# A change to a kernel

A Trainium2 kernel in raw Bass. Each change is traced through the code before it is run; then its result is given, and at the end why.

## The inputs

From the reference program:

~~~python
kernel_name = 'mk_decoder_preln_d1_seqx_r4_23ee3c'
~~~

The reference program's inputs, by name, type and shape:

~~~text
x: float32 [4, 512, 512]
ctx_512: float32 [4, 512, 128]
L0_attn_weight_qkv: float32 [3072, 512]
L0_attn_weight_proj: float32 [512, 2048]
L0_ffn_gate_w: float32 [8, 512]
L0_ffn_w1: float32 [8, 352, 512]
L0_ffn_w2: float32 [8, 352, 512]
L0_ffn_w3: float32 [8, 512, 352]
L0_ffn_sw1: float32 [704, 512]
L0_ffn_sw2: float32 [704, 512]
L0_ffn_sw3: float32 [512, 704]
~~~

## The kernel

This version passes the check below. Parts that the changes do not touch are left out, as marked.

~~~python
from collections import namedtuple
from contextlib import ExitStack
import concourse.bass as bass
from concourse import mybir
P = 128
ALU = mybir.AluOpType
ACT = mybir.ActivationFunctionType
AX_X = mybir.AxisListType.X
F32 = mybir.dt.float32
F32R = mybir.dt.float32r
BF16 = mybir.dt.bfloat16
BATCH, SEQ, HID = 4, 512, 512
TOK_TILES = SEQ // P
TILES = BATCH * TOK_TILES
KC = HID // P
GROUPS, QPG, D = 4, 4, 128
NPROJ = QPG + 2
# ... lines 18 to 21 left out
PROJ_ORDER = [QPG, QPG + 1, 0, 1, 2, 3]
UNITS = QPG * TOK_TILES
N_HEAD = BATCH * QPG
# ... lines 25 to 27 left out
for batch, steps in ((2, [(0, s) for s in (0, 2, 4, 6, 8, 10, 11, 12, 13, 14, 15)]),
                     (3, [(1, s) for s in (0, 1, 6, 8, 9, 10, 11, 12, 13, 14)] + [(2, 1)])):
    tiles = [batch * TOK_TILES + t for t in range(TOK_TILES)]
    for at, ops in zip(steps, [[("stats", tiles[0])], [("stats", tiles[1])], [("stats", tiles[2])],
# ... lines 32 to 34 left out
        LATE_TILES[at] = ops
class Count:
    def __init__(self, sem, start=0):
        self.sem, self.start, self.n = sem, start, 0
    def mark(self, ins):
        ins.then_inc(self.sem, 1)
        self.n += 1
        return self.start + self.n
    def seal(self, eng, ins):
        eng.wait_ge(self.sem, self.mark(ins))
def side_work(b, first, last):
    plan = {1: ["q3"], 7: ["k"], 9: ["v"], 11: ["q0"], 13: ["q1"], 15: ["vt", "q2"]}
# ... lines 47 to 53 stand in the diff
FIRST_TURNS = [("k", 0), ("q", 0), ("q", 1), ("m", 0)]
S_FIRST = 30
# ... lines 56 to 73 stand in the diff
            if b == 0 and s in SPLIT_OUT:
                ops.append(("split_out", SPLIT_OUT.index(s)))
            if b == BATCH - 1 and 2 <= s < 2 + NPROJ and not last:
                ops.append(("split_in", s - 2))
            ops += [("chain", c, b if (c, s) == ("q3", 1) else (b + 1) % BATCH) for c in plan.get(s, []) if c[0] != "y"]
            ops += [("out", int(c[1]), b if s > UNITS else b - 1) for c in plan.get(s, []) if c[0] == "y"]
            ops += LATE_TILES.get((b, s), []) if first else []
            ops += START_CHAINS.get((b, s), []) if last else []
            if s <= UNITS + 1 and done % TOK_TILES == 0 and (done >= TOK_TILES or not first):
                ops.append(("pv", done // TOK_TILES - 1))
            if s <= UNITS and (done >= 0 or not first):
                ops.append(("turn", done))
            ops += START_END.get((b, s), []) if last else []
    return ops
PROLOGUE = [(0, ()), (1, ()), (2, ()), (3, range(4, EARLY_TILES)), (4, ())]
N_PRE = len(PROLOGUE)
def is_chain(op):
    return op[0] in ("out", "xt") or (op[0] == "chain" and op[1] != "vt")
def is_turn(op):
    return op[0] == "turn" or (op[0] == "chain" and op[1] == "vt")
FIRST, MIDDLE, LAST = (True, False), (False, False), (False, True)
# ... lines 95 to 100 stand in the diff
def walk(place):
    c, t, k = (TOK_TILES - N_LATE, 1, 0) if place == FIRST else (0, 0, 0)
    for op in STEPS[place]:
        yield op, c, t, k
        c += is_chain(op)
        t += is_turn(op)
        k += is_chain(op) and op[0] == "chain"
def chains_done(g, c):
    return N_PRE - TOK_TILES + N_LATE + N_CHAIN * g + c + 1
def turns_done(g, t):
    return N_TURN * g + t + 1
def lows_of(g, k):
    return N_PRE - 1 + (NPROJ - 1) * (BATCH * g + k // NPROJ) + k % NPROJ - (k % NPROJ > 2)
def head_ready(g, b, h):
    return lows_of(g, NPROJ * b + 1 if h == QPG - 1 else NPROJ * (b - 1) + 4 + h)
def last_use(piece):
    return next(c for op, c, t, k in walk(MIDDLE) if op[0] == "chain" and op[2] == BATCH - 1 and is_chain(op)
# ... lines 118 to 120 left out
def columns(piece):
    p = PROJ_ORDER[piece]
    return slice(p * P, (p + 1) * P)
def unit_of(u):
    return u // UNITS % BATCH, u // TOK_TILES % QPG, u % TOK_TILES
def products(pe, dst, pairs):
    for n, (lhs, rhs) in enumerate(pairs):
        last = pe.matmul(dst, lhs, rhs, start=(n == 0), stop=(n == len(pairs) - 1))
    return last
# ... lines 130 to 137 left out
def gather_moments(eng, count, st, first, n, s_var):
    tiles = slice(first, first + n)
    eng.wait_ge(count.sem, count.start + count.n)
    count.mark(eng.memset(st["nt"][:, tiles], 0.0))
    for t in range(first, first + n):
        ready = count.mark(eng.bn_aggr(st["mv"][:, t, :], st["stats"][:, t, :]))
    eng.wait_ge(count.sem, ready)
    eng.tensor_scalar(st["ve"][:, tiles], st["mv"][:, tiles, 1], EPS, None, ALU.add).then_inc(s_var, 1)
def roots(eng, count, st, first, n, s_pow, pow_value):
    tiles = slice(first, first + n)
# ... lines 148 to 151 left out
    count.seal(eng, eng.tensor_scalar(nt, nt, -0.5, 1.5, ALU.mult, ALU.add))
    count.seal(eng, eng.tensor_tensor(rstd, rstd, nt, ALU.mult))
KV, XG, XD = 8, 4, 16
# ... lines 155 to 159 left out
S_UNITS = XG * TOK_TILES
# ... lines 161 to 166 left out
    if k == 4 and m % KV == 1 and m + KV < ITEMS:
        return [("k", m // KV + 1)]
    if k == 6 and m >= 2:
        return [("o", m - 2)]
    return []
def cross_steps(m):
    ops = []
    for k in range(8):
        at = S_FIRST + S_UNITS * m + 2 * k
        units = [("s", n) for n in (at, at + 1) if n < S_UNITS * ITEMS]
        ops += units[0:1]
# ... lines 178 to 183 stand in the diff
        ops.append(("end", k))
    return ops
X_TURNS = FIRST_TURNS + [op[1:] for item in range(ITEMS + 2) for op in cross_steps(item) if op[0] == "t"]
def taken(kind, n):
    return sum(what != "o" for what, _ in X_TURNS[:X_TURNS.index((kind, n)) + 1])
def score_of(u):
    return u // 8 * 2 + u % 2, u % 8 // 2
def block_of(n):
    return n // 8 * 2 + n % 2, n // 2 % TOK_TILES, n ^ 1
def half_of(h, rows):
    return slice(h % 2 * SLOT, h % 2 * SLOT + rows)
# ... lines 195 to 201 left out
TOP = 2
N_ROUTED = (TOP * BATCH * SEQ - EXPERTS) // P + EXPERTS
# ... lines 204 to 209 left out
THRESHOLDS = BATCH * SEQ // BIG
# ... lines 211 to 215 left out
RING = 3
# ... lines 217 to 221 left out
def ffn_steps():
# ... lines 223 to 226 left out
    for s in range(N_SLOT):
        for _ in range(2 if COLUMN[s] < N_BIG else 1):
            steps.append(Step(x, 2 + s, x, True, True))
# ... lines 230 to 237 left out
LOAD_LAST = [max(i for i, s in enumerate(FFN) if s.load == n) for n in range(N_LOAD)]
# ... lines 239 to 247 left out
def taken_by(n, vector):
    return sum((routed(m) is None) == vector for m in range(n + 1))
# ... lines 250 to 255 left out
TURNS = [("g", 0), ("x", 0)] + [("g", t) for t in range(1, EARLY_LOGITS)]
# ... lines 257 to 263 left out
def mixed_before(i):
    plan = {4: 4, 5: 8, 6: 13, 7: 18, 8: 23, 9: 28}
    return plan.get(i - TAIL_AT, 0) if i < N_FFN else TOP * TILES
def build(nc, x, ctx_in, w_qkv_t, w_proj_t, gate_t, w1_t, w2_t, w3_t, kinds, out):
# ... lines 268 to 273 left out
    w_v = w_qkv_t.rearrange("(c p) (g n) -> g p c n", p=P, g=GROUPS)
    wo_v = w_proj_t.rearrange("(g h p) n -> g p h n", p=P, g=GROUPS)
    with ExitStack() as whole:
# ... lines 277 to 280 left out
        ps = whole.enter_context(nc.psum_tensor("ps", [P, 8, 512], F32))
        res = keep("res", [P, TILES, HID])
# ... lines 283 to 311 left out
        s_g = sem("s_g")
# ... lines 313 to 315 left out
        s_res = sem("s_res")
        S_BANK, T_BANK, O_BANK, G_BANK = 0, 2, 4, 6
# ... lines 318 to 335 left out
        s_xmax = sem("s_xmax")
# ... lines 337 to 372 left out
        s_si = sem("s_si")
        s_hd = sem("s_hd")
        s_ht = sem("s_ht")
        s_hh = sem("s_hh")
        s_hl = sem("s_hl")
        s_y = sem("s_y")
        s_ya = sem("s_ya")
        s_yd = sem("s_yd")
        s_ys = [sem(f"s_ys{n}") for n in range(Y_RING)]
        s_back = [sem(f"s_back{n}") for n in range(8)]
        s_mix = sem("s_mix")
# ... lines 384 to 389 stand in the diff
            return pa.enter_context(nc.sbuf_tensor(name, shape, dt))
        xh = sba("xh", [P, KC, BATCH * SEQ], F32R)
        with ExitStack() as come:
            staged = come.enter_context(nc.sbuf_tensor("staged", [P, KC, BATCH * SEQ], F32))
        xl = sba("xl", [P, KC, BATCH * SEQ], F32R)
        wh = sba("wh", [P, KC, NPROJ * P], F32R)
        woh = sba("woh", [P, QPG, HID], F32R)
        with ExitStack() as come:
            w_raw = come.enter_context(nc.sbuf_tensor("w_raw", [P, KC, NPROJ * P], F32))
            wo_raw = come.enter_context(nc.sbuf_tensor("wo_raw", [P, QPG, HID], F32))
        wl = sba("wl", [P, KC, NPROJ * P], F32R)
        wol = sba("wol", [P, QPG, HID], F32R)
        qh = sba("qh", [P, QPG, SEQ], F32R)
        ql = sba("ql", [P, QPG, SEQ], F32R)
        kh = sba("kh", [P, 2, SEQ], F32R)
        kl = sba("kl", [P, 2, SEQ], F32R)
        v_t = sba("v_t", [P, SEQ])
# ... lines 407 to 412 left out
        ah = sba("ah", [P, QPG, SEQ], F32R)
        al = sba("al", [P, QPG, SEQ], F32R)
        mask = sba("mask", [P, SEQ])
# ... lines 416 to 420 left out
        def sbb(name, shape, dt=F32):
            return pb.enter_context(nc.sbuf_tensor(name, shape, dt))
        xn = sbb("xn", [P, TOK_TILES, HID])
        ctx_s = sbb("ctx_s", [P, TOK_TILES, KV * XD])
        ctx_p = sbb("ctx_p", [P, TOK_TILES, KV * XD])
        vx = sbb("vx", [P, 2, KV, TOK_TILES, VW])
        k_raw = sbb("k_raw", [P, SEQ])
        k_hi = sbb("k_hi", [P, SEQ])
        k_lo = sbb("k_lo", [P, SEQ])
        q_raw = sbb("q_raw", [P, SEQ])
        q_hi = sbb("q_hi", [P, SEQ])
        q_lo = sbb("q_lo", [P, SEQ])
        xmax = sbb("xmax", [P, 2, 2, 2, TOK_TILES])
        xm = sbb("xm", [P, 2, 2, 2, 2 * TOK_TILES])
        m_t = sbb("m_t", [P, 2, P])
        k3 = sbb("k3", [P, KV, SEQ])
        q3 = sbb("q3", [P, 4, 2, SEQ])
        o_t = sbb("o_t", [P, 2, SEQ])
        xp = sbb("xp", [P, 2, XG, TOK_TILES, SEQ])
        xrec = sbb("xrec", [P, TOK_TILES * XG])
        xo = sbb("xo", [P, 2, TOK_TILES * XG, XD])
        pb.close()
        pc = ExitStack()
        def sbc(name, shape, dt=F32):
            return pc.enter_context(nc.sbuf_tensor(name, shape, dt))
        def block_of_weights(n):
            w12h, w3h = sbc(f"w12h{n}", [P, KC, 2, WIDE], F32R), sbc(f"w3h{n}", [P, WC, HID], F32R)
            with ExitStack() as come:
                w12_raw = come.enter_context(nc.sbuf_tensor(f"w12_raw{n}", [P, KC, 2, WIDE], F32))
                w3_raw = come.enter_context(nc.sbuf_tensor(f"w3_raw{n}", [P, WC, HID], F32))
            w12l, w3l = sbc(f"w12l{n}", [P, KC, 2, WIDE], F32R), sbc(f"w3l{n}", [P, WC, HID], F32R)
            return w12_raw, w3_raw, w12h, w12l, w3h, w3l
        pd = ExitStack()
        fn_all = pd.enter_context(nc.sbuf_tensor("fn_all", [P, TILES, HID], F32))
        pd.close()
# ... lines 456 to 475 left out
        place = sbc("place", [P, TOP, TILES], mybir.dt.int32)
# ... lines 477 to 506 left out
        k_way = nc.dram_tensor("k_way", (2, X_PART, KV, SEQ), F32).ap()
        q_way = nc.dram_tensor("q_way", (2, X_PART, 2 * XG, SEQ), F32).ap()
        m_way = nc.dram_tensor("m_way", (2, 2, 2, 2, SEQ), F32).ap()
        block = whole.enter_context(nc.Block())
        @block.sync
        def _(sp):
            for b in range(BATCH):
                sp.dma_start(res[:, b * TOK_TILES:(b + 1) * TOK_TILES, :], x_v[b]).then_inc(s_x[b], 16)
# ... lines 515 to 518 left out
            for g in range(GROUPS - 1):
                for n in range(NPROJ):
                    sp.wait_ge(s_g, chains_done(g, last_use(n)))
                    sp.dma_start(w_raw[:, :, columns(n)], w_v[g + 1][:, :, columns(n)]).then_inc(s_wp[n], 16)
                sp.wait_ge(s_g, chains_done(g + 1, TOK_TILES))
                sp.dma_start(wo_raw[:, :, :], wo_v[g + 1]).then_inc(s_wo, 16)
            sp.wait_ge(s_q, N_QKV * GROUPS)
# ... lines 526 to 548 left out
            def take_keys(b, part):
                kvs = slice(part * KV // 2, (part + 1) * KV // 2)
# ... lines 551 to 556 left out
            def take_queries(m):
# ... lines 558 to 560 left out
                for side in range(2):
                    at = m % 2 * XG + side
                    sp.dma_start(q3[side * SLOT:side * SLOT + X_PART, m % 4, :, :],
                                 q_way[m // 2 % 2, :, at:at + 3:2, :]).then_inc(s_xq3[m % 4], 16)
# ... lines 565 to 576 left out
            for side in range(2):
                sp.dma_start(k3[side * SLOT + X_PART:side * SLOT + X_ROWS, :, :],
                             q3[0:2, 0, 0:1, :].to_broadcast([2, KV, SEQ])).then_inc(s_one, 16)
# ... lines 580 to 590 left out
            def load_piece(which, load):
# ... lines 592 to 597 left out
                if load >= RING:
                    last = LOAD_LAST[load - RING]
                    if which < 2:
                        sp.wait_ge((s_h1, s_h2)[which], last + 1)
                    else:
                        sp.wait_ge(s_y, last + 1)
# ... lines 604 to 674 left out
            for b in range(2):
                sp.wait_ge(s_mix, TOP * TOK_TILES * (b + 1))
                sp.dma_start(out_v[b], res[:, b * TOK_TILES:(b + 1) * TOK_TILES, :]).then_inc(s_out, 16)
            for t in range(2 * TOK_TILES, TILES, 2):
                sp.wait_ge(s_yd, t + 2)
                sp.wait_ge(s_mix, TOP * (t + 2))
                sp.dma_start(out_v[t // TOK_TILES][:, t % TOK_TILES:t % TOK_TILES + 2, :], res[:, t:t + 2, :])\
# ... lines 682 to 684 left out
        def _(pool):
# ... lines 686 to 692 left out
            pool.affine_select(out=mask[:, SEQ - P:], in_=mask[:, SEQ - P:], compare_op=ALU.is_ge, fill=MASKED, base=0,
                               pattern=[[-1, P]], channel_multiplier=1).then_inc(s_cst, 1)
            def power(b, value):
                tiles = slice(b * TOK_TILES, (b + 1) * TOK_TILES)
# ... lines 697 to 701 left out
            pool.wait_ge(s_q, N_QKV * GROUPS)
            one = ones[:, :]
            pool.tensor_tensor(q3[0:2, 0, 0, :].bitcast(F32R), one[0:2].to_broadcast([2, SEQ]), one[0:2].to_broadcast([2, SEQ]), ALU.mult)\
                .then_inc(s_pc, 1)
            def both_parts(raw, hi, lo, s_hi, s_lo, n):
                pool.tensor_tensor(hi[:, :].bitcast(F32R), raw[:, :], one.to_broadcast([P, SEQ]), ALU.mult).then_inc(s_hi, 1)
# ... lines 708 to 742 left out
            def split_maxima(m):
                pool.wait_ge(s_xmax, S_UNITS * (m + 1))
# ... lines 745 to 752 left out
            def add_result(n):
                pool.wait_ge(s_od, n + 1)
                at = n % KV * XG * XD
                dst = res[:, :, :].rearrange("p (b t) c -> p b t c", b=BATCH)[:, n // KV, :, at:at + XG * XD]
                pool.tensor_tensor(dst, xo[:, n % 2].rearrange("p (t h) d -> p t (h d)", t=TOK_TILES), dst, ALU.add)\
# ... lines 758 to 765 left out
            def cross(m):
                b, kv = m // KV, m % KV
                if m == KV:
                    pool.wait_ge(s_res, GROUPS * TILES + 1)
# ... lines 770 to 788 left out
            def power_next(b):
                tiles = slice(0, TOK_TILES)
# ... lines 791 to 810 left out
            pool.tensor_scalar(rev[:, :], numbers, -1.0, float(EXPERTS), ALU.mult, ALU.add).then_inc(s_num, 1)
            pool.tensor_scalar(back[:, :], number[:, 0:N_SMALL], -1.0, float(N_SMALL - 1), ALU.mult, ALU.add)\
                .then_inc(s_num, 1)
            for k in range(2):
                pool.tensor_scalar(full[:, k, :], number[:, 0:THRESHOLDS], float(BIG), float(k * P), ALU.mult, ALU.add)\
# ... lines 816 to 819 left out
            for t in range(TILES):
                for r in range(TOP):
                    pool.indirect_dma_start(rows_x, bass.IndirectOffsetOnAxis(ap=place[:, r, t:t + 1], axis=0),
# ... lines 823 to 825 left out
            for n in range(TOP * TILES):
# ... lines 827 to 829 left out
                pool.indirect_dma_start(mixed[:, n % 8, :], None, rows_y,
                                        bass.IndirectOffsetOnAxis(ap=place[:, r, t:t + 1], axis=0))\
                    .then_inc(s_back[n % 8], 16)
        @block.tensor
        def _(pe):
            pe.wait_ge(s_cst, 6)
            def turn_tile(t):
# ... lines 837 to 839 left out
                for c in range(KC):
                    last = turned(pe, ps[:, S_BANK + t % 4, c * P:(c + 1) * P],
                                  staged[:, c, t * P:(t + 1) * P], ident[:, :])
                last.then_inc(s_xt, 1)
            for t in range(TOK_TILES):
                turn_tile(t)
            def project(piece, b, bank, low_of=None):
                toks = slice(b * SEQ, (b + 1) * SEQ)
                parts = [(w[:, c, columns(piece)], xx[:, c, toks]) for w, xx in ((wh, xh), (wl, xh), (wh, xl))
                         for c in range(KC)]
                for n, (lhs, rhs) in enumerate(parts):
                    if low_of is not None and n == 2 * KC:
                        pe.wait_ge(s_xl, low_of)
                    ins = pe.matmul(ps[:, G_BANK + bank, :], lhs, rhs, start=(n == 0), stop=(n == len(parts) - 1))
                ins.then_inc(s_g, 1)
            def turn_v(bank):
                for t in range(TOK_TILES):
                    last = turned(pe, ps[:, T_BANK + bank, t * P:(t + 1) * P], v_t[:, t * P:(t + 1) * P], ident[:, :])
                last.then_inc(s_t, 1)
            def scores(u):
                b, h, i = unit_of(u)
                w = (i + 1) * P
                products(pe, ps[:, S_BANK + u % 2, 0:w],
# ... lines 863 to 880 left out
            def chain_taken(g, place, c):
                before = [(op, k) for op, n, t, k in walk(place) if is_chain(op) and n == c - 2]
                if not before:
                    pe.wait_ge(s_ql, lows_of(g, 0))
                elif before[0][0][0] == "out":
                    i, b = before[0][0][1:]
                    pe.wait_ge(s_res, TILES * g + b * TOK_TILES + i + 2)
# ... lines 888 to 893 left out
            def turn_up(kind, n):
# ... lines 895 to 899 left out
                elif kind == "q":
                    pe.wait_ge(s_xn2, TOK_TILES * (n // (KV // 2) + 1))
                    at = n % (KV // 2) * P
                    for i in range(TOK_TILES):
                        ins = turned(pe, ps[:, XT, i * P:(i + 1) * P],
                                     xn[:, i, at:at + P], ident[:, :])
                else:
                    pe.wait_ge(s_ml, n + 1)
                    ins = turned(pe, ps[0:32, XT, 0:P], xm[:, n % 2].rearrange("p s l h -> p (s l h)"), ident[:, :])
                ins.then_inc({"k": s_kt, "q": s_qt, "m": s_mt}[kind], 1)
            def score(u, bank):
                m = u // S_UNITS
                if u % S_UNITS == 0:
                    pe.wait_ge(s_xk3[m % KV // (KV // 2)], 32 * (m // KV + 1))
                    pe.wait_ge(s_xq3[m % 4], 32 * (m // 4 + 1))
                h, i = score_of(u % S_UNITS)
                rows = half_of(h, X_PART)
                pe.matmul(ps[:, bank, :], q3[rows, m % 4, h // 2, i * P:(i + 1) * P].bitcast(F32R),
                          k3[rows, m % KV, :].bitcast(F32R), start=True, stop=True).then_inc(s_xs, 1)
# ... lines 919 to 931 stand in the diff
                        if op[1] == "m":
                            pe.wait_ge(s_xmax, 20)
                        else:
                            chain_taken(g, place, c + (c - 1) % 2)
                        if op != ("first_t",) + FIRST_TURNS[0]:
                            pe.wait_ge(s_ta, taken(*op[1:]) - 1)
                        turn_up(*op[1:])
                    elif op[0] == "first_s":
                        first_score(op[1], g, place, c)
                    elif op[0] == "score":
                        u = op[1]
                        if u % TOK_TILES == 0:
                            pe.wait_ge(s_ql, head_ready(g, u // UNITS, unit_of(u)[1]))
# ... lines 945 to 947 left out
                    elif op[0] == "turn":
                        pe.wait_ge(s_pn, N_UNIT * g + op[1] + 1)
                        pe.wait_ge(s_tl, turns_done(g, t) - 1)
                        for j in range(op[1] % TOK_TILES + 1):
                            ins = turned(pe, ps[:, T_BANK + (1 + t) % 2, j * P:(j + 1) * P],
                                               probs[op[1] % 4][:, j * P:(j + 1) * P], ident[:, :])
                        ins.then_inc(s_t, 1)
                    elif op[0] == "pv":
                        b, h = op[1] // QPG, op[1] % QPG
                        pe.wait_ge(s_tl, turns_done(g, t))
                        for j in reversed(range(TOK_TILES)):
# ... lines 959 to 963 left out
                            if j == TOK_TILES // 2 and place == LAST:
                                for u in START_MID.get(op[1], ()):
                                    first_score(u, g, place, c)
                        pv.then_inc(s_pv, 1)
                    elif op[0] == "out":
                        i, b = op[1:]
                        if i == 0:
                            pe.wait_ge(s_al, N_HEAD * g + QPG * (b + 1))
                            pe.wait_ge(s_wl, N_SPLIT * g + (N_SPLIT if b >= 0 else 0))
                            if place == LAST and b == BATCH - 1:
                                pe.wait_ge(s_xmax, LATE_FIRST)
# ... lines 975 to 984 stand in the diff
                        for j in range(KC):
                            ins = turned(pe, ps[:, G_BANK + c % 2, j * P:(j + 1) * P],
                                         staged[:, j, op[1] * P:(op[1] + 1) * P], ident[:, :])
                        ins.then_inc(s_g, 1)
                    elif is_chain(op):
                        n = piece_of(op[1])
                        if place == FIRST and op[1] == "k" and op[2] >= EARLY_TILES // TOK_TILES:
                            pe.wait_ge(s_xl, TOK_TILES * (op[2] + 1))
                        if op[2] == 0:
                            pe.wait_ge(s_wl, N_SPLIT * g + (NPROJ if op[1] == "q3" else N_SPLIT + n + 1))
                        chain_taken(g, place, c)
                        project(n, op[2], c % 2)
                    elif op[0] == "chain":
                        pe.wait_ge(s_q, N_PRE + N_QKV * g + k - 1)
                        pe.wait_ge(s_tl, turns_done(g, t) - 1)
                        turn_v((1 + t) % 2)
            group(0, FIRST)
# ... lines 1002 to 1008 stand in the diff
                        kind, n = op[1:]
                        at = X_TURNS.index((kind, n))
                        if X_TURNS[at - 1][0] == "o":
                            pe.wait_ge(s_od, X_TURNS[at - 1][1] + 1)
                        else:
                            pe.wait_ge(s_ta, taken(*X_TURNS[at - 1]))
                        if kind != "o":
                            turn_up(kind, n)
                        else:
                            pe.wait_ge(s_oe, n + 1)
                            for i in range(TOK_TILES):
# ... lines 1020 to 1025 stand in the diff
                        score(u, XS + u % 3)
                    elif op[0] == "st":
                        h, t, n = block_of(op[1])
                        if n == 0:
                            pe.wait_ge(s_m3[m % 2], 32 * (m // 2 + 1))
                        n += S_UNITS * m
                        if n >= 3:
                            pe.wait_ge(s_xe, n - 2)
                        rows = half_of(h, X_ROWS)
                        pe.matmul(ps[:, XST + n % 3, :], k3[rows, m % KV, t * P:(t + 1) * P].bitcast(F32R),
                                  q3[rows, m % 4, h // 2, :].bitcast(F32R), start=True, stop=True).then_inc(s_st, 1)
                    elif op[0] == "pv":
# ... lines 1038 to 1044 stand in the diff
                            ins = pe.matmul(ps[VW * h:VW * (h + 1), XO, :], vx[:, n // KV % 2, n % KV, j, :],
                                            xp[:, n % 2, h, j, :], start=(j == 0), stop=(j == TOK_TILES - 1),
                                            tile_position=(0, VW * h))
                        if j == TOK_TILES - 1:
                            ins.then_inc(s_xpv, 1)
            for m in range(ITEMS + 2):
                cross(m)
            pe.wait_ge(s_to, ITEMS)
            def bank_of_turn(kind, n):
                at = TURNS.index((kind, n))
                if at >= 2:
                    before, m = TURNS[at - 2]
                    pe.wait_ge(s_gh if before == "g" else s_fl, m + 1)
                return TURN + at % 2
            def turn_row(bank, src):
                for c in range(KC):
                    ins = turned(pe, ps[:, bank, c * P:(c + 1) * P], src[:, c * P:(c + 1) * P], ident[:, :])
# ... lines 1062 to 1065 left out
            def turn_x(n):
                bank = bank_of_turn("x", n)
# ... lines 1068 to 1076 left out
                turn_row(bank, src).then_inc(s_ft, 1)
# ... lines 1078 to 1093 left out
            def hidden(i):
# ... lines 1095 to 1099 left out
                for k in range(2):
# ... lines 1101 to 1104 left out
                    products(pe, ps[:, (H1, H2)[k], 0:WIDE],
# ... lines 1106 to 1119 left out
            def results(i):
# ... lines 1121 to 1129 left out
                for a, w in ((hh, w3h), (hh, w3l), (hl, w3h)):
                    for k in range(WC):
                        rows = P if k + 1 < WC else ROWS_LAST
                        pairs.append((a[0:rows, i % 2, k, :], w[buf][0:rows, k, :]))
# ... lines 1134 to 1161 left out
        def _(act):
            act.nop().then_inc(s_exp, 1)
            act.nop().then_inc(s_te, 1)
            def high(t, bank):
                act.copy(xh[:, :, t * P:(t + 1) * P],
                         ps[:, bank, :].rearrange("p (c n) -> p c n", c=KC)).then_inc(s_xh, 1)
# ... lines 1168 to 1173 left out
            def take(piece, b, bank):
                name = PROJ_ORDER[piece]
                src = ps[:, G_BANK + bank, :]
# ... lines 1177 to 1183 left out
            def exponentials(g, u):
                w = (u % TOK_TILES + 1) * P
                act.wait_ge(s_max, N_UNIT * g + u + 1)
                act.activation(probs[u % 4][:, 0:w], probs[u % 4][:, 0:w], ACT.Exp, scale=-1.0,
# ... lines 1188 to 1194 left out
            for n, behind in PROLOGUE:
                act.wait_ge(s_g, n + 1)
# ... lines 1197 to 1202 left out
            act.copy(vh[:, 0, :, :], ps[:, T_BANK + 1, :].rearrange("p (j d) -> p j d", j=TOK_TILES)).then_inc(s_te, 1)
# ... lines 1204 to 1213 left out
            def group(g, place):
                for op, c, t, k in walk(place):
# ... lines 1216 to 1219 left out
                    elif op[0] == "split_out":
                        if op[1] == 0:
                            act.wait_ge(s_wo, 16 * g + 16)
                        act.copy(woh[:, op[1], :], wo_raw[:, op[1], :]).then_inc(s_wh, 1)
                    elif op[0] == "split_in":
                        split_in(op[1], 16 * g + 32)
                    elif op[0] == "turn":
                        i = op[1] % TOK_TILES
                        act.wait_ge(s_t, turns_done(g, t))
                        act.copy(pth[:, i:4 * i + 1:3, :],
                                 ps[:, T_BANK + (1 + t) % 2, 0:(i + 1) * P].rearrange("p (j n) -> p j n", n=P))\
                           .then_inc(s_te, 1)
                    elif op[0] == "pv":
                        act.wait_ge(s_pv, N_HEAD * g + op[1] + 1)
                        act.copy(ah[:, op[1] % QPG, :], ps[:, O_BANK + op[1] % 2, :]).then_inc(s_ah, 1)
                    elif op[0] == "xt":
                        act.wait_ge(s_g, chains_done(g, c))
                        high(op[1], G_BANK + c % 2)
                    elif op[0] == "chain" and is_chain(op):
                        act.wait_ge(s_g, chains_done(g, c))
                        take(piece_of(op[1]), op[2], c % 2).then_inc(s_q, 1)
                    elif op[0] == "chain":
                        act.wait_ge(s_t, turns_done(g, t))
                        act.copy(vh[:, op[2] % 2, :, :],
                                 ps[:, T_BANK + (1 + t) % 2, :].rearrange("p (j d) -> p j d", j=TOK_TILES))\
                           .then_inc(s_te, 1)
            group(0, FIRST)
            for g in range(1, GROUPS - 1):
                group(g, MIDDLE)
            group(GROUPS - 1, LAST)
            def cross(m):
                for op in cross_steps(m):
                    if op[0] == "st":
                        h, t, n = block_of(op[1])
                        n += S_UNITS * m
                        act.wait_ge(s_st, n + 1)
                        act.activation(xp[:, m % 2, h, t, :], ps[:, XST + n % 3, :], ACT.Exp,
                                       scale=X_SCALE).then_inc(s_xe, 1)
                    elif op[0] == "t" and op[1] != "o":
                        take_turned(op[1], op[2])
                    elif op == ("pv", TOK_TILES - 1):
                        act.wait_ge(s_xpv, m)
                        act.copy(o_t[:, (m - 1) % 2, :], ps[:, XO, :]).then_inc(s_oe, 1)
            for m in range(ITEMS + 2):
                cross(m)
            def take_for_logits(t):
                act.wait_ge(s_gt, t + 1)
                if t >= 2:
                    act.wait_ge(s_lg, t - 1)
                act.copy(xg[:, t % 2], ps[:, TURN + TURNS.index(("g", t)) % 2, :].rearrange("p (c n) -> p c n", c=KC))\
                    .then_inc(s_gh, 1)
# ... lines 1271 to 1308 left out
            for i in range(N_FFN):
# ... lines 1310 to 1325 left out
                if i == PICK_STEP:
                    act.wait_ge(s_lb, 1)
                    act.activation(gprob[:, :, :], logit[:, :, :], ACT.Exp).then_inc(s_la, 1)
            high_hidden(N_FFN - 1)
        @block.vector
        def _(dve):
            dve.nop().then_inc(s_res, 1)
            dve.nop().then_inc(s_tl, 1)
            count = Count(s_dve)
            def low(t, bank):
                dve.wait_ge(s_xh, t + 1)
                cols = slice(t * P, (t + 1) * P)
                dve.tensor_tensor(xl[:, :, cols], ps[:, bank, :].rearrange("p (c n) -> p c n", c=KC),
                                  xh[:, :, cols].bitcast(F32), ALU.subtract).then_inc(s_xl, 1)
            def moments_of(b):
                dve.wait_ge(s_x[b], 16)
                moments(dve, count, res[:, b * TOK_TILES:(b + 1) * TOK_TILES, :], norm, b * TOK_TILES, TOK_TILES, s_var)
            def roots_of(b):
                roots(dve, count, norm, b * TOK_TILES, TOK_TILES, s_pow, b + 1)
            def normal(dst, t):
                return dve.tensor_scalar(dst, res[:, t, :], mv[:, t, 0:1], rstd[:, t:t + 1], ALU.subtract, ALU.mult)
            def turnable(t):
                dve.tensor_scalar(staged[:, :, t * P:(t + 1) * P], res[:, t, :].rearrange("p (c n) -> p c n", c=KC),
                                  mv[:, t, 0:1], rstd[:, t:t + 1], ALU.subtract, ALU.mult).then_inc(s_xn, 1)
            def low_chain(piece, b, bank, value):
                dve.wait_ge(s_q, value)
                src = ps[:, G_BANK + bank, :]
# ... lines 1353 to 1359 left out
            def low_values(b, bank, value):
                dve.wait_ge(s_te, value)
                dve.tensor_tensor(vl[:, b % 2, :, :], ps[:, T_BANK + bank, :].rearrange("p (j d) -> p j d", j=TOK_TILES),
# ... lines 1363 to 1374 left out
            def maxima(g, u):
                w = (u % TOK_TILES + 1) * P
                dve.wait_ge(s_s, N_UNIT * g + u + 1)
                dve.tensor_tensor_reduce(probs[u % 4][:, 0:w], ps[:, S_BANK + u % 2, 0:w], mask[:, SEQ - w:],
                                         -1.0, LARGEST, ALU.add, ALU.min,
# ... lines 1380 to 1405 left out
            res_b = res[:, :, :].rearrange("p (b t) c -> p b t c", b=BATCH)
            def query(b, t):
                at = "p (a d j) -> p a j d"
                dve.tensor_scalar(xn[:, t, :].rearrange(at, d=XD, j=2 * XG),
                                  res_b[:, b, t, :].rearrange("p (a j d) -> p a j d", d=XD, j=2 * XG), mv[:, t, 0:1],
# ... lines 1411 to 1414 left out
            def maximum(u, bank):
# ... lines 1416 to 1420 left out
                dve.tensor_reduce(xmax[:, m % 2, h % 2, h // 2, i:i + 1], ps[:, bank, :], AX_X, ALU.max,
                                  negate=True).then_inc(s_xmax, 1)
            def low_turned(g, op, t):
                i = op[1] % TOK_TILES
                dve.wait_ge(s_te, turns_done(g, t) + 1)
                dve.tensor_tensor(ptl[:, i:4 * i + 1:3, :],
                                  ps[:, T_BANK + (1 + t) % 2, 0:(i + 1) * P].rearrange("p (j n) -> p j n", n=P),
                                  pth[:, i:4 * i + 1:3, :].bitcast(F32), ALU.subtract).then_inc(s_tl, 1)
            def low_result(g, n):
                dve.wait_ge(s_ah, N_HEAD * g + n + 1)
                dve.tensor_tensor(al[:, n % QPG, :], ps[:, O_BANK + n % 2, :], ah[:, n % QPG, :].bitcast(F32),
                                  ALU.subtract).then_inc(s_al, 1)
            def last_turns(place):
                turns = []
                for op, c, t, k in walk(place):
                    if op[0] == "score":
                        turns = []
# ... lines 1438 to 1443 stand in the diff
                late = None
                lag = [] if place == FIRST else [(op, t - N_TURN) for op, t in last_turns(MIDDLE)]
                for op, c, t, k in walk(place):
                    if op[0] == "moments":
                        dve.wait_ge(s_res, TILES * g + TOK_TILES + 1)
                        moments(dve, count, res_b[:, 0], norm, 0, TOK_TILES, s_var)
                    elif op[0] == "roots":
                        roots(dve, count, norm, 0, TOK_TILES, s_pow, BATCH + 1)
                    elif op[0] == "queries":
                        dve.wait_ge(s_q, N_QKV * GROUPS)
                        queries(0)
                    elif op[0] == "first_s":
                        maximum(op[1], first_bank(op[1]))
                    elif op[0] == "stats":
                        if op[1] % TOK_TILES == 0:
                            dve.wait_ge(s_x[op[1] // TOK_TILES], 16)
                        tile_moments(dve, count, res[:, op[1] - op[1] % TOK_TILES:], norm, op[1] - op[1] % TOK_TILES,
# ... lines 1461 to 1467 left out
                    elif op[0] == "xt":
                        low(op[1], G_BANK + c % 2)
                    if op[0] == "score" and (op[1] - 1) % UNITS == UNITS - 2 and lag:
# ... lines 1471 to 1478 left out
                    if lag and (op[0] in ("score", "pv") or (place == LAST and op[0] == "turn" and op[1] >= N_UNIT - 2)):
# ... lines 1480 to 1485 left out
                    if op[0] == "turn":
                        lag.append((op, t))
                    elif op[0] == "chain" and is_chain(op):
# ... lines 1489 to 1491 left out
                        low_values(op[2], (1 + t) % 2, turns_done(g, t) + 1)
                    elif op[0] == "split_out":
                        split(wol[:, op[1], :], woh[:, op[1], :], wo_raw[:, op[1], :],
                              N_SPLIT * g + NPROJ + op[1] + 1)
                    elif op[0] == "split_in":
                        split_in(op[1], N_SPLIT * g + N_SPLIT + op[1] + 1)
                    elif op[0] == "pv":
                        for u in START_MID.get(op[1], ()) if place == LAST else ():
                            maximum(u, first_bank(u))
                        if place == LAST and N_HEAD - QPG <= op[1] < N_HEAD - 1:
                            late = op[1]
# ... lines 1503 to 1512 stand in the diff
                return count.n
            base = count.n
            used = group(0, FIRST, base)
            base += used - N_UNIT
            for g in range(1, GROUPS - 1):
                used = group(g, MIDDLE, N_UNIT * g + base)
            assert used == N_UNIT
            used = group(GROUPS - 1, LAST, N_UNIT * (GROUPS - 1) + base)
            count = Count(s_dve, N_UNIT * (GROUPS - 1) + base + used)
            def norm_piece(b, kv, k):
                if b == BATCH - 1:
# ... lines 1524 to 1541 left out
                    t = QUERY_AT.index((kv, k))
                    if t == 0:
                        dve.wait_ge(s_qt, KV // 2 * (b + 1))
                    query(b + 1, t)
            def divide(n, ready):
                dve.wait_ge(s_dve, ready)
                if n >= 2:
                    dve.wait_ge(s_to, n - 1)
                o = ps[:, XT, :].rearrange("p (g d) -> p g d", d=VW)
                dve.tensor_tensor(xo[:, n % 2], o[:, :, 0:XD],
                                  xrec[:, :].unsqueeze(2).to_broadcast([P, TOK_TILES * XG, XD]), ALU.mult)\
                    .then_inc(s_od, 1)
# ... lines 1554 to 1559 stand in the diff
                        divide(*pending)
                        pending = None
                    if op[0] == "end" and m < ITEMS:
                        norm_piece(m // KV, m % KV, op[1])
                    if op[:2] == ("t", "o"):
                        n = op[2]
                        dve.wait_ge(s_ot, n + 1)
                        o = ps[:, XT, :].rearrange("p (g d) -> p g d", d=VW)
                        pending = n, count.mark(dve.reciprocal(xrec[:, :], o[:, :, XD]))
            for m in range(ITEMS + 2):
                cross(m)
# ... lines 1571 to 1593 left out
            def add_result(n):
# ... lines 1595 to 1598 left out
                dve.tensor_tensor(res[:, t, :], ps[:, HY + n % 2, :], res[:, t, :], ALU.add).then_inc(s_yd, 1)
            def mix(n):
# ... lines 1601 to 1606 left out
                dve.scalar_tensor_tensor(res[:, t, :], mixed[:, n % 8, :], share[:, r, t:t + 1], res[:, t, :],
                                         ALU.mult, ALU.add).then_inc(s_mix, 1)
# ... lines 1609 to 1612 left out
            def softmax_and_picks():
# ... lines 1614 to 1617 left out
                count.seal(dve, dve.tensor_reduce(gmax[:, :], gprob[:, :, :], AX_X, ALU.add))
# ... lines 1619 to 1621 left out
                for r in range(TOP):
# ... lines 1623 to 1627 left out
                    if r == 0:
                        count.seal(dve, dve.tensor_scalar(ghit[:, :, :], pick[:, 0], -4.0, None, ALU.mult))
                        count.seal(dve, dve.tensor_tensor(gprob[:, :, :], gprob[:, :, :], ghit[:, :, :], ALU.add))
                dve.tensor_tensor(chosen[:, :, :], pick[:, 0], pick[:, 1], ALU.add).then_inc(s_pick, 1)
            def places():
# ... lines 1633 to 1638 left out
                count.seal(dve, dve.tensor_reduce(counts_e[:, :, :], grid[:, :, :, :], AX_X, ALU.add))
# ... lines 1640 to 1642 left out
                count.seal(dve, dve.tensor_reduce(ends[:, :, :], grid[:, :, :, :], AX_X, ALU.add))
                count.seal(dve, dve.tensor_tensor(begins[:, :, :], ends[:, :, :], counts_e[:, :, :], ALU.subtract))
                count.seal(dve, dve.tensor_scalar(limit[:, :], counts_e[:, 1, :], float(BIG), None, ALU.mult))
                count.seal(dve, dve.tensor_scalar(shift[:, :], begins[:, 0, :], -float(P), float((N_ROUTED - 1) * P),
                                                  ALU.mult, ALU.add))
                count.seal(dve, dve.scalar_tensor_tensor(shift[:, :], ends[:, 1, :], -float(BIG), shift[:, :],
                                                         ALU.mult, ALU.add))
# ... lines 1650 to 1653 left out
                count.seal(dve, dve.tensor_tensor(gpos[:, :, :], rank, per_tile(total[:, :]), ALU.add))
                count.seal(dve, dve.tensor_tensor(ghit[:, :, :], ghit[:, :, :], gpos[:, :, :], ALU.add))
                for r in range(TOP):
                    count.seal(dve, dve.tensor_tensor(pick[:, r], pick[:, r], ghit[:, :, :], ALU.mult))
                    count.seal(dve, dve.tensor_reduce(place_f[:, r, :], pick[:, r], AX_X, ALU.add))
                dve.tensor_copy(place[:, :, :], place_f[:, :, :]).then_inc(s_place, 1)
            def slots():
# ... lines 1661 to 1667 left out
                count.seal(dve, dve.tensor_reduce(slot_f[:, :], grid_s[:, :, :], AX_X, ALU.add))
                count.seal(dve, dve.tensor_tensor(grid_b[:, :, :], along(back[:, :], N_SMALL), over(ends[:, 0, :], N_SMALL),
                                                  ALU.is_ge))
                count.seal(dve, dve.tensor_reduce(back_f[:, :], grid_b[:, :, :], AX_X, ALU.add))
                count.seal(dve, dve.tensor_scalar(free_f[:, :], back_f[:, :], float(EXPERTS), None, ALU.is_ge))
                count.seal(dve, dve.scalar_tensor_tensor(small, small, float(EXPERTS), free_f[:, :], ALU.subtract, ALU.mult))
                count.seal(dve, dve.tensor_tensor(small, small, back_f[:, :], ALU.add))
# ... lines 1675 to 1716 left out
def kernel(x, ctx_512, L0_attn_weight_qkv, L0_attn_weight_proj, L0_ffn_gate_w, L0_ffn_w1, L0_ffn_w2, L0_ffn_w3,
# ... lines 1718 to 1747 left out
    out = nc.dram_tensor("out", (BATCH, SEQ, HID), F32, kind="ExternalOutput").ap()
# ... lines 1749 to 1751 left out
~~~

## The check

Each version is built for the chip and then run in the instruction-level simulator with its race detector on. The run must end, and the outputs must be finite and agree with the reference within bounds. A version can fail by a data race, a semaphore race, a deadlock, NaN or inf, wrong values, a read of memory that it has not written, or a refusal by the build. The simulator fills memory that was never written with NaN and refuses most reads of bytes that still belong to an earlier tile.

## Change 1, to the kernel above

~~~diff
--- before.py
+++ after.py
@@ -47,7 +47,7 @@
     if b == BATCH - 2 and last:
         plan[14], plan[15] = ["q2"], ["vt", "q3"]
     if b == BATCH - 1 and last:
-        plan = {18: ["y0"], 19: ["y1"], 20: ["y2", "y3"]}
+        plan = {18: ["y0"]}
     if b > 0 or not first:
         plan[3], plan[4], plan[5] = ["y0"], ["y1", "y2"], ["y3"]
     return plan
@@ -56,18 +56,18 @@
 START_CHAINS = {(2, 6): [("moments",)], (2, 8): [("roots",)], (3, 1): [("queries",)]}
 START_END = {(3, 1): [("first_t", "k", 0)], (3, 2): [("first_t", "q", 0)], (3, 4): [("first_t", "q", 1)],
              (3, 14): [("first_t", "m", 0)]}
-for at, us in ((6, (0, 1)), (7, (2, 3)), (8, (4, 5)), (10, (10, 11)), (11, (12, 13)), (12, (14, 15)), (18, (24, 25)),
-               (19, (26, 27)), (20, (28, 29))):
+for at, us in ((6, (0, 1)), (7, (2, 3)), (8, (4, 5)), (10, (10, 11)), (11, (12, 13)), (12, (14, 15)), (17, (28, 29))):
     START_END[3, at] = [("first_s", u) for u in us]
 for at, us in ((9, (6, 7)), (13, (16, 17)), (17, (20, 21))):
     START_CHAINS[3, at] = [("first_s", u) for u in us]
-START_MID = {N_HEAD - 3: (8, 9), N_HEAD - 2: (18, 19), N_HEAD - 1: (22, 23)}
-LATE_FIRST = 24
+START_MID = {N_HEAD - 3: (8, 9), N_HEAD - 2: (18, 19), N_HEAD - 1: (22, 23, 24, 25, 26, 27)}
+LATE_FIRST, LAST_FIRST = 24, 28
+ITEM_OUTS = {1: 1, 3: 2, 5: 3}
 def attention_steps(first, last):
     ops = []
     for b in range(BATCH):
         plan = side_work(b, first, last)
-        for s in range(UNITS + (5 if b == BATCH - 1 and last else 0)):
+        for s in range(UNITS + (3 if b == BATCH - 1 and last else 0)):
             score, done = b * UNITS + s + 1, b * UNITS + s - 1
             if s < UNITS and score < BATCH * UNITS + (not last):
                 ops.append(("score", score))
@@ -95,6 +95,7 @@
 STEPS = {place: attention_steps(*place) for place in (FIRST, MIDDLE, LAST)}
 N_CHAIN = sum(map(is_chain, STEPS[MIDDLE]))
 N_TURN = sum(map(is_turn, STEPS[MIDDLE]))
+LAST_CHAINS = sum(map(is_chain, STEPS[LAST]))
 N_UNIT, N_QKV, N_SPLIT = BATCH * UNITS, BATCH * NPROJ, NPROJ + QPG
 assert N_CHAIN % 2 == 0 and N_TURN % 2 == 0 and N_HEAD % 2 == 0
 N_LATE = TILES - EARLY_TILES
@@ -178,6 +179,8 @@
         if m < ITEMS:
             ops += [("st", 2 * k + 1), ("st", 2 * k)]
         ops += units[1:]
+        if m == 0 and k in ITEM_OUTS:
+            ops.append(("out", ITEM_OUTS[k]))
         ops += [("t",) + turn for turn in turns_in(m, k)]
         if 1 <= m <= ITEMS and k % 2:
             ops.append(("pv", k // 2))
@@ -384,6 +387,8 @@
         H1, H2, HT, HY, TURN, LOGIT, RANK = 0, 1, 2, 3, 5, 7, 7
         XST, XS, XO, XT = 0, 3, 6, 7
         def first_bank(u):
+            if LATE_FIRST + 2 <= u < LAST_FIRST:
+                return T_BANK + u % 2
             return (G_BANK if u < LATE_FIRST else S_BANK) + u % 2
         pa = ExitStack()
         def sba(name, shape, dt=F32):
@@ -919,13 +924,20 @@
             def first_score(u, g, place, c):
                 if u < 2:
                     chain_taken(g, place, c + (c + u) % 2)
-                elif u not in (LATE_FIRST, LATE_FIRST + 1):
+                elif u < LATE_FIRST:
                     pe.wait_ge(s_xmax, u - 1)
+                elif u >= LAST_FIRST:
+                    pe.wait_ge(s_xmax, u - 3)
                 if u == 1:
                     pe.wait_ge(s_ta, taken("q", 1))
                 if u == 21:
                     pe.wait_ge(s_ta, taken("m", 0))
                 score(u, first_bank(u))
+            def output(i, bank):
+                toks = slice(i * P, (i + 1) * P)
+                products(pe, ps[:, bank, :],
+                         [(a[:, h, toks], w[:, h, :])
+                          for a, w in ((ah, woh), (ah, wol), (al, woh)) for h in range(QPG)]).then_inc(s_g, 1)
             def group(g, place):
                 for op, c, t, k in walk(place):
                     if op[0] == "first_t":
@@ -975,10 +987,7 @@
                         chain_taken(g, place, c)
                         if place == LAST and b == BATCH - 2 and c % 2:
                             pe.wait_ge(s_ta, taken("q", int(i == TOK_TILES - 1)))
-                        toks = slice(i * P, (i + 1) * P)
-                        products(pe, ps[:, G_BANK + c % 2, :],
-                                 [(a[:, h, toks], w[:, h, :])
-                                  for a, w in ((ah, woh), (ah, wol), (al, woh)) for h in range(QPG)]).then_inc(s_g, 1)
+                        output(i, XO if place == LAST and b == BATCH - 1 else G_BANK + c % 2)
                     elif op[0] == "xt":
                         pe.wait_ge(s_xn, op[1] + 1)
                         chain_taken(g, place, c)
@@ -1002,7 +1011,6 @@
             for g in range(1, GROUPS - 1):
                 group(g, MIDDLE)
             group(GROUPS - 1, LAST)
-            pe.wait_ge(s_res, GROUPS * TILES + 1)
             def cross(m):
                 for op in cross_steps(m):
                     if op[0] == "t":
@@ -1020,6 +1028,9 @@
                                 ins = turned(pe, ps[:, XT, i * P:(i + 1) * P], o_t[:, n % 2, i * P:(i + 1) * P],
                                              ident[:, :])
                             ins.then_inc(s_ot, 1)
+                    elif op[0] == "out":
+                        pe.wait_ge(s_res, GROUPS * TILES - TOK_TILES + op[1] + 1)
+                        output(op[1], XO)
                     elif op[0] == "s":
                         u = op[1]
                         pe.wait_ge(s_xmax, max(S_FIRST, u - 2))
@@ -1038,7 +1049,9 @@
                         j, n = op[1], m - 1
                         if j == 0:
                             pe.wait_ge(s_vx, n // KV + 1)
-                            if n:
+                            if n == 0:
+                                pe.wait_ge(s_res, GROUPS * TILES + 1)
+                            else:
                                 pe.wait_ge(s_oe, n)
                         pe.wait_ge(s_xe, S_UNITS * m - 2 * (TOK_TILES - 1 - j))
                         for h in range(XG):
@@ -1438,6 +1451,9 @@
                     if op[0] == "turn":
                         turns.append((op, t))
                 return turns
+            def output(tile, bank, ready):
+                dve.wait_ge(s_g, ready)
+                dve.tensor_tensor(res[:, tile, :], ps[:, bank, :], res[:, tile, :], ALU.add).then_inc(s_res, 1)
             def group(g, place, base):
                 count = Count(s_dve, base)
                 weighed = 0
@@ -1503,10 +1519,8 @@
                         else:
                             low_result(g, op[1])
                     elif op[0] == "out":
-                        tile = op[2] % BATCH * TOK_TILES + op[1]
-                        dve.wait_ge(s_g, chains_done(g, c))
-                        dve.tensor_tensor(res[:, tile, :], ps[:, G_BANK + c % 2, :], res[:, tile, :], ALU.add)\
-                           .then_inc(s_res, 1)
+                        late_out = place == LAST and op[2] == BATCH - 1
+                        output(op[2] % BATCH * TOK_TILES + op[1], XO if late_out else G_BANK + c % 2, chains_done(g, c))
                 if place == LAST:
                     for turn in lag:
                         low_turned(g, *turn)
@@ -1554,6 +1568,8 @@
             def cross(m):
                 pending = None
                 for op in cross_steps(m):
+                    if op[0] == "out":
+                        output(TILES - TOK_TILES + op[1], XO, chains_done(GROUPS - 1, LAST_CHAINS - 1 + op[1]))
                     if op[0] == "s":
                         maximum(op[1], XS + op[1] % 3)
                     if op[0] in ("s", "end") and pending is not None:
~~~

### Trace

1. Hunks in order.
 - `side_work`: LAST batch 3 keeps only `y0` at s=18.
 - START tables: first scores 24-27 join pv 15, 28 and 29 move to s=17. `LAST_FIRST`, `ITEM_OUTS` are new, and the loop ends at s=18.
 - `LAST_CHAINS`: a count for s_g.
 - `cross_steps`: ("out", 1..3) in item 0 at k=1, 3, 5.
 - `first_bank`: 26, 27 go to PSUM banks 2, 3.
 - `first_score`: new s_xmax waits. `output` on PE: reads ah, al, woh, wol.
 - PE out: y0 of batch 3 goes to XO (bank 6).
 - PE: `pe.wait_ge(s_res, GROUPS * TILES + 1)` before `cross` is removed. New "out" branch in `cross`.
 - PE pv: the s_res wait reappears at item 1, j=0.
 - DVE: `output` helper, late bank XO, "out" in `cross`.

2. First scores. At s=17 the order is 20, 21, then pv 15 with 22-27 in its middle, then 28, 29. Scores 22 and 23 wait for s_xmax 21 and 22, so 20 and 21 have left banks 6 and 7. Scores 24 and 25 use banks 0 and 1. The last attention score there was unit 63, whose turn at s=16 waited on `s_pn`, downstream of its maximum. Scores 26 and 27 use banks 2 and 3; pv 15 began with `pe.wait_ge(s_tl, turns_done(g, t))`, so ScalarE and VectorE are through with every turn. Scores 28 and 29 wait for s_xmax 25 and 26, which are 24 and 25 read. These banks hold no conflict.

3. y0 into bank 6. Its last user is score 22. The `i == 0` branch waits `s_xmax` for 24, which covers 22 and 23, and `s_al` for 48+16=64. chain_taken looks up y2 of batch 2 and waits for s_res 48+8+2+2=60, which matches the nop plus outputs counted. VectorE reads XO under chains_done(g, c). The bank closes.

4. Counts for y1-y3. y0 has chain index LAST_CHAINS-1, so y1 is LAST_CHAINS-1+1, matching `LAST_CHAINS - 1 + op[1]`. On PE, y1 waits for s_res 64-4+1+1=62: the nop, 48 of earlier groups, 12 of batches 0-2, and y0. y2 waits 63, y3 64. Item 1's pv waits 65 before touching XO. Each overwrite of bank 6 follows the previous read.

5. Can the queues block one another? At k=1 PE issues s32, two st, s33 (s_xmax 31), then y1. VectorE at k=1 takes maxima 32, 33, then output 1. The orders agree, and y1 needs only y0's addition, which precedes `cross` on VectorE. No cycle.

6. PSUM at the start of cross. Score 30 waits for s_xmax 30, so every first score is read; bank 3 held 27. Scores 31 and 32 use banks 4 and 5, freed by s_al 64. The st products use banks 0, 1, 2, which held 28, 29 and 26, all read by s_xmax 30. PSUM holds.

7. What else did the removed wait order? It put every cross product behind all 16 outputs of group 3, and so every ScalarE exponential (`act.wait_ge(s_st, n + 1)`) behind the last read of woh, wol, ah and al. Now y1, y2, y3 read these within item 0. Does any SBUF tensor written in item 0 share their bytes?

8. Layout, in bytes per partition from the start of the `pa` stack. xh is 4*2048*4=32768. `staged` is released, so xl lies at 32768-65536. wh takes 12288, to 77824. woh is 77824-86016. w_raw and wo_raw are released and reused: wl 86016-98304, wol 98304-106496. Then qh, ql 8192 each, kh, kl 4096 each, v_t 2048, the unseen tensors, ah, al, mask.

9. `pb` from its start: xn 8192, ctx_s and ctx_p 2048 each, vx 2*8*4*32*4=8192 (VW taken as 32, since `tile_position=(0, VW * h)` has four column tiles of 32), six 2048 tensors: 32768. xmax 128, xm 256, m_t 1024: 34176. k3 and q3 16384 each: 66944. o_t 4096: 71040. xp is 65536, 71040-136576.

10. Do the stacks share a base? The lines that end `pa` and open `pb` are left out. The printed sizes bear on it: the printed part of pa exceeds 140 KiB, pb is about 136 KiB, and res takes 32 KiB more; the Trainium skill's SBUF page gives 224 KiB per partition, about 208 usable. Both cannot stand side by side. The code also waits `pool.wait_ge(s_q, N_QKV * GROUPS)` before its first write of q3, which fits q3 reusing xh, xl or wh. With a common base, k3 and q3 end at 66944, inside that dead region, and xp reaches over woh. A shift large enough to lift xp past wol (over 35000 bytes) would put k3 and q3 on woh, wl and wol while batch 2's outputs still read woh and wol, so the passing code would not stand.

11. Item 0 by hand. `act.activation(xp[:, m % 2, h, t, :], ...)` writes at 71040 + 8192h + 2048t. k=0: ops 1 and 0 give h=1, t=0 (n=0) and h=0, t=0 (n=1). h=1, t=0 is 79232-81280, inside woh. k=1: op 3 gives n=2, h=1, t=1, 81280-83328, inside woh again. Then y1 is issued, reading all of woh[:, h, :] for h 0-3, with ah and again with al.

12. Does anything order those? The st with n=3 at k=1 waits for s_xe 1, so exponential 0 is before y1: y1 certainly reads an exponential in place of woh bytes. Exponential 2 waits for s_st 3, an increment of a product that PE issues before y1. ScalarE then writes 81280-83328 while PE runs y1's twelve products; y1 waits only for s_res 62, set by VectorE after y0. Nothing makes ScalarE wait for y1, nor PE for s_xe 3 before y1. That is an unordered write and read of the same SBUF bytes. Exponential 0 against y0 is safe: the PE page says matmuls complete in program order, and y0 precedes st.

13. y2 and y3 repeat it: by k=3, h=1, t=3 is 85376-87424, over woh's end, and at k=4 on, h=3 at 95616 upward reaches wol at 98304.

14. Weighing. Banks, counts and queue order hold. The removed s_res wait was also the guard for woh and wol bytes reused by xp, and its replacement at item 1's pv comes too late. Values would also be wrong, but the race detector meets the unordered access during item 0, before any comparison of outputs. The forecast is a data race between ScalarE's exponentials into xp and PE's reads of woh; the remaining doubt is the unprinted opening of `pb`.

Verdict before the run: it fails with a data race (chance of passing: 5 in 100).

### Result

The version read memory that it had not written, or went out of bounds.

~~~text
RuntimeError: Attempt to read data for sbuf tensor woh (id: 19) accessed memory that's potentially conflicting with
  - xp (line 427, 
~~~

## Trying a fix

Steps 11 and 12 found it: y1 reads woh (id 19) after item 0's exponentials have written xp there. The named line 427 is sbb's return, shifted by five. The cut list may hold more; step 13's wol has the same fault, so both need bytes that item 0 leaves alone.

~~~diff
--- before.py
+++ after.py
@@ -441,6 +441,10 @@
         k3 = sbb("k3", [P, KV, SEQ])
         q3 = sbb("q3", [P, 4, 2, SEQ])
+        xp = {}
+        for n, h in ((0, 0), (1, 0)):
+            xp[n, h] = sbb(f"xp{n}{h}", [P, TOK_TILES, SEQ])
         o_t = sbb("o_t", [P, 2, SEQ])
-        xp = sbb("xp", [P, 2, XG, TOK_TILES, SEQ])
+        for n, h in ((0, 1), (1, 1), (1, 2), (0, 2), (0, 3), (1, 3)):
+            xp[n, h] = sbb(f"xp{n}{h}", [P, TOK_TILES, SEQ])
         xrec = sbb("xrec", [P, TOK_TILES * XG])
         xo = sbb("xo", [P, 2, TOK_TILES * XG, XD])
@@ -1057,5 +1061,5 @@
                         for h in range(XG):
                             ins = pe.matmul(ps[VW * h:VW * (h + 1), XO, :], vx[:, n // KV % 2, n % KV, j, :],
-                                            xp[:, n % 2, h, j, :], start=(j == 0), stop=(j == TOK_TILES - 1),
+                                            xp[n % 2, h][:, j, :], start=(j == 0), stop=(j == TOK_TILES - 1),
                                             tile_position=(0, VW * h))
                         if j == TOK_TILES - 1:
@@ -1267,5 +1271,5 @@
                         n += S_UNITS * m
                         act.wait_ge(s_st, n + 1)
-                        act.activation(xp[:, m % 2, h, t, :], ps[:, XST + n % 3, :], ACT.Exp,
+                        act.activation(xp[m % 2, h][:, t, :], ps[:, XST + n % 3, :], ACT.Exp,
                                        scale=X_SCALE).then_inc(s_xe, 1)
                     elif op[0] == "t" and op[1] != "o":
~~~

Item 0's pieces now lie at 66944-75136, 87424-95616 and 112000-128384, outside woh (77824-86016) and wol (98304-106496). Pieces over those are first written in item 1, behind y3 in PE order, as is o_t. The stack's total stays 138688. The risks are an unprinted use of xp and the bases: a shift down over 1408 bytes or up over 2688 breaks the fit. ah and al likely lie higher. Chance of passing: 77 in 100.

The patched version passed the check.

The run bears out the relocation: the patched version passed, with `woh` and `wol` out of reach of item 0's exponentials. It was not run on a chip. The patch cures the fault and gives up no part of the change. It rested on readings of left-out lines, among them a common stack base and no further use of `xp`; the pass agrees with both, but does not measure the base, and no hunk was tested alone.

## Why change 1 failed

The deciding rule is the check's: in most reads, bytes now owned by another tensor may not be read as the old one. In the passing kernel `pe.wait_ge(s_res, GROUPS * TILES + 1)` held every cross product, and so every exponential, behind all outputs. A chip would be harmed: y1 would multiply by exponentials (not run).

The trace in hindsight. The cause was reached in steps 8 to 12; step 14 chose the wrong class. It said "the race detector meets the unordered access during item 0, before any comparison of outputs", weighing the race only against wrong values. The check as printed also "refuses most reads of bytes that still belong to an earlier tile", and no step tested the overlap against that.

Step 12 already held the decider: exponential 0 is ordered before y1 through `pe.wait_ge(s_xe, n - 2)`, so the foreign read is certain on every schedule. It comes with y1's first product, which reads `woh[:, 0, :]` at 77824-79872, while the bytes of exponential 2, 81280-83328, are read only by y1's later products. Step 14's own ranking, by what the run meets first, then puts the read ahead.

Step 14's doubt about the opening of `pb` is settled as far as the fault goes: the message puts `xp` on bytes of `woh`. The patched version, laid out by the common base and the VW of 32 that the trace assumed, passes.

To carry over. When a removed wait lets an old tensor be read after a tensor sharing its bytes has been written, add up both address ranges and ask whether some write is ordered before the read. If it is, expect this check, which refuses most such reads, to refuse the read, and put a race on the same bytes above it only if the race is met earlier in the run.
